# A change to a kernel

A Trainium2 kernel in Tile for eight cores. Each change is traced through the code before it is run; then its result is given, and at the end why.

## The inputs

From the reference program:

~~~python
kernel_name = 'mk_prb_d1_jaxref_r8_948615'
~~~

The reference program's inputs, by name, type and shape, before any split over the cores:

~~~text
L0_attn_x: bfloat16 [8, 512, 128]
L0_attn_Wq: bfloat16 [128, 128]
L0_attn_Wk: bfloat16 [128, 128]
L0_attn_Wv: bfloat16 [128, 128]
L0_ffn_gate_w: bfloat16 [32, 128]
L0_ffn_e_bias: bfloat16 [32]
L0_ffn_up_w: bfloat16 [32, 64, 128]
L0_ffn_down_w: bfloat16 [32, 128, 64]
L0_ffn_shared_up_w: bfloat16 [256, 128]
L0_ffn_shared_down_w: bfloat16 [128, 256]
~~~

## The kernel

This version passes the check below.

~~~python
import math
import numpy as np
import concourse.bass as bass
import concourse.tile as tile
from concourse import mybir
from concourse.masks import make_identity
from concourse.libnrt import (
    PhysicalAddress,
    get_dma_mask_from_physical,
    logical_to_physical_core_id,
)
F32 = mybir.dt.float32
BF16 = mybir.dt.bfloat16
AF = mybir.ActivationFunctionType
ALU = mybir.AluOpType
AX = mybir.AxisListType
ENG = mybir.EngineType
P = 128
NC_ = 4
H = 16
HD = 8
E = 32
NEG = -3.0e38
def input_shard_spec():
    return {"L0_attn_x": (("core_a", "core_b", "hbm"), None, None)}
def _tables():
    p = np.arange(P)
    mask = ((p % 64) // HD)[:, None] == np.arange(8)[None, :]
    theta = 1.0 / 10000.0 ** (np.arange(0, HD, 2, dtype=np.float64) / HD)
    ang = np.arange(8, dtype=np.float64)[:, None] * theta[None, :]
    g = np.concatenate(
        [(np.cos(ang) + np.sin(ang)) ** 2, (np.cos(ang) - np.sin(ang)) ** 2], axis=1
    ) / math.sqrt(HD)
    rope = np.tile(g, (1, H)).T
    tab = np.concatenate([rope[:, :, None], rope[:, :, None] * mask[:, None, :]], axis=2)
    return np.concatenate([tab.reshape(P, 72), mask], axis=1).astype(np.float32)
def kernel(tc, ins, outs):
    nc = tc.nc
    x = ins["L0_attn_x"]
    out = outs[0]
    tab_np = _tables()
    tab_d = nc.inline_tensor(tab_np, name="tabt")
    from contextlib import ExitStack
    with ExitStack() as st:
        cp = st.enter_context(tc.sbuf_pool(name="const", bufs=1))
        wp = st.enter_context(tc.sbuf_pool(name="work", bufs=3))
        pp = st.enter_context(tc.psum_pool(name="ps", bufs=1))
        def T(shape, dt, name):
            return cp.tile(shape, dt, name=name)
        pieces = [(0, 3), (3, 4)]
        recv = [T([P, 8, hi - lo, P], BF16, f"recv{lo}") for lo, hi in pieces]
        cc = st.enter_context(
            tc.collective(
                replica_groups=[list(range(8))],
                shared_outs=[r[:] for r in recv],
                sems=len(pieces),
            )
        )
        ms = tc.manual_schedule(engines={ENG.PE, ENG.Activation, ENG.DVE, ENG.Pool})
        ms.__enter__()
        identt = T([P, P], BF16, "ident")
        make_identity(nc, identt[:])
        ident = identt[:]
        cen = T([P, P], BF16, "cen")
        nc.gpsimd.tensor_scalar(cen[:], identt[:], 1.0 / P, None, ALU.subtract)
        vaug = T([P, NC_, H, HD + 1], BF16, "vaug")
        nc.gpsimd.memset(vaug[:, :, :, HD : HD + 1], 1.0)
        xs = T([P, NC_, P], BF16, "xs")
        nc.sync.dma_start(out=xs[:], in_=x[0].rearrange("(p c) d -> p c d", c=NC_))
        nc.scalar.preload_act_table_set("natural_log_exp_and_others")
        wk = T([P, P], BF16, "wk")
        wq = T([P, P], BF16, "wq")
        wv = T([P, P], BF16, "wv")
        nc.scalar.dma_start(out=wk[:], in_=ins["L0_attn_Wk"][:, :])
        nc.sync.dma_start(out=wq[:], in_=ins["L0_attn_Wq"][:, :])
        tab = T([P, 80], F32, "tab")
        nc.scalar.dma_start(out=tab[:], in_=tab_d[:, :])
        gw = T([E, P], BF16, "gw")
        nc.sync.dma_start(out=gw[:], in_=ins["L0_ffn_gate_w"][:, :])
        up = T([P, 16, P], BF16, "up")
        nc.sync.dma_start(
            out=up[:], in_=ins["L0_ffn_up_w"].rearrange("e i h -> (e i) h").rearrange("(p a) h -> p a h", a=16)
        )
        nc.scalar.dma_start(out=wv[:], in_=ins["L0_attn_Wv"][:, :])
        su = T([P, 2, P], BF16, "su")
        nc.sync.dma_start(out=su[:], in_=ins["L0_ffn_shared_up_w"].rearrange("(p b) h -> p b h", b=2))
        dn = T([P, E, 64], BF16, "dn")
        nc.sync.dma_start(out=dn[:], in_=ins["L0_ffn_down_w"].rearrange("e h i -> h e i"))
        pid = nc.gpsimd.partition_id()
        rm = T([P, 9], F32, "rm")
        nc.gpsimd.tensor_copy(rm[:], tab[:, bass.ds(pid * 9, 9)])
        mask = T([P, 8, P], BF16, "mask")
        for lo in (4, 0):
            nc.gpsimd.tensor_copy(
                mask[:, lo : lo + 4, :], tab[:, 72 + lo : 76 + lo].unsqueeze(2).to_broadcast([P, 4, P])
            )
        eb = T([P, E], BF16, "eb")
        sd = T([P, 2 * P], BF16, "sd")
        KT = T([P, NC_ * P], BF16, "KT")
        KZ = T([P, 2, NC_ * P], BF16, "KZ")
        nc.vector.memset(KZ[64:128, 0, :], 0.0)
        nc.vector.memset(KZ[0:64, 1, :], 0.0)
        eps = T([P, 1], F32, "eps")
        nc.vector.memset(eps[:], 1e-5)
        def psum(tag, shape, dt, bufs):
            return pp.tile(shape, dt, tag=tag, name=tag, bufs=bufs)
        def tmp_ps(shape, dt):
            return psum("u", shape, dt, 2)
        st6 = T([P, NC_, 6], F32, "st6")
        mv = T([P, NC_, 2], F32, "mv")
        lnv = T([P, NC_], F32, "lnv")
        rstd = T([P, NC_], F32, "rstd")
        xn = T([P, NC_, P], BF16, "xn")
        def xn_chunk(c, eng=nc.vector):
            eng.tensor_scalar(
                xn[:, c, :], xs[:, c, :], mv[:, c, 0:1], rstd[:, c : c + 1], ALU.subtract, ALU.mult
            )
        def rstd_of(lo, hi):
            nc.scalar.activation(lnv[:, lo:hi], mv[:, lo:hi, 1], AF.Ln, bias=eps[:])
            nc.scalar.activation(rstd[:, lo:hi], lnv[:, lo:hi], AF.Exp, scale=-0.5)
        nc.vector.bn_stats(st6[:, 0, :], xs[:, 0, :])
        nc.vector.bn_aggr(mv[:, 0, :], st6[:, 0, :])
        rstd_of(0, 1)
        for c in range(1, NC_):
            nc.vector.bn_stats(st6[:, c, :], xs[:, c, :])
        xn_chunk(0)
        for c in range(1, NC_):
            nc.vector.bn_aggr(mv[:, c, :], st6[:, c, :])
        xT_ps = tmp_ps([P, NC_, P], BF16)
        for c in range(NC_):
            nc.tensor.transpose(xT_ps[:, c, :], xs[:, c, :], ident)
        wT_ps = psum("y", [P, 2, P], BF16, 1)
        wT = T([P, 3, P], BF16, "wT")
        for j, w in enumerate((wk, wq)):
            nc.tensor.transpose(wT_ps[:, j, :], w[:], ident)
        xT = T([P, NC_ * P], BF16, "xT")
        nc.scalar.copy(xT[:], xT_ps[:].rearrange("p c t -> p (c t)"))
        nc.vector.tensor_copy(wT[:, 0:2, :], wT_ps[:])
        xnT = T([P, NC_ * P], BF16, "xnT")
        QT = T([P, NC_, P], BF16, "QT")
        Qm = [T([P, 8, P], BF16, f"Qm{c}") for c in range(NC_)]
        def trans(ps, lo, hi):
            for c in range(lo, hi):
                nc.tensor.transpose(ps[:, c - lo, :], xn[:, c, :], ident)
        def proj(j, lo, hi, ps):
            nc.tensor.matmul(ps[:], wT[:, j, :], xnT[:, lo * P : hi * P], start=True, stop=True)
        def masks(eng, c, lo, hi):
            n = hi - lo
            eng.tensor_tensor(
                Qm[c][:, lo:hi, :],
                QT[:, c, :].unsqueeze(1).to_broadcast([P, n, P]),
                mask[:, lo:hi, :],
                ALU.mult,
            )
        units = [(c, kt, jj) for c in range(NC_) for kt in range(NC_) for jj in range(2)]
        NU = len(units)
        full_rows = set(range(4, 12))
        s_t = {}
        p_t = {}
        o_t = {}
        tn = [None] * NC_
        def QK(n):
            if n >= NU:
                return
            c, kt, jj = units[n]
            s_t[n] = psum("s", [P, 2, 512], F32, 2)
            for k in range(2):
                lo, hi = (0, P) if n in full_rows else (64 * k, 64 * k + 64)
                kcol = slice(kt * P, (kt + 1) * P)
                nc.tensor.matmul(
                    s_t[n][:, k, :],
                    KZ[:, k, kcol] if n in full_rows else KT[lo:hi, kcol],
                    Qm[c][lo:hi, 4 * jj : 4 * jj + 4].rearrange("p i q -> p (i q)"),
                    start=True, stop=True,
                )
        def EXP(n):
            p_t[n] = wp.tile([P, 8, P], BF16, tag="pt", name="pt", bufs=6)
            nc.scalar.activation(
                p_t[n][:].rearrange("p i q -> p (i q)"), s_t[n][:].rearrange("p a b -> p (a b)"), AF.Exp
            )
        def PV(n):
            c, kt, jj = units[n]
            if n % 8 == 0:
                o_t[c] = psum("o", [P, H, HD + 1], F32, 1)
            o_ps = o_t[c]
            for k in range(8):
                h = 8 * (k // 4) + 4 * jj + k % 4
                nc.tensor.matmul(
                    o_ps[:, h, :], p_t[n][:, k, :], vaug[:, kt, h, :],
                    start=(n % 8 == 0 and k == 0), stop=(n % 8 == 7 and k == 7), skip_group_check=True,
                )
            if n % 8 == 7:
                rd = wp.tile([P, H], F32, tag="rd", name="rd")
                nc.vector.reciprocal(rd[:], o_ps[:, :, HD])
                tn[c] = T([P, H, HD], F32, f"tn{c}")
                nc.vector.tensor_tensor(
                    tn[c][:], o_ps[:, :, 0:HD], rd[:].unsqueeze(2).to_broadcast([P, H, HD]), ALU.mult
                )
        upT = T([P, 16, P], BF16, "upT")
        dnT = T([P, 16, P], BF16, "dnT")
        shT = T([P, 4, P], BF16, "shT")
        dflat = dn[:].rearrange("p e i -> p (e i)").rearrange("p (q a) -> p a q", a=16)
        sdv = sd[:].rearrange("p (q b) -> p b q", b=2)
        def wtrans(which, g, copy, defer=None, tp=None):
            n = 8 if g < 2 else 4
            if tp is None:
                tp = tmp_ps([P, n, P], BF16)
            for k in range(n):
                if g < 2:
                    src = dflat[:, 8 * g + k, :] if which else up[:, 8 * g + k, :]
                else:
                    src = sdv[:, k - 2, :] if k >= 2 else su[:, k, :]
                nc.tensor.transpose(tp[:, k, :], src, ident)
            if copy is None:
                return tp
            if g < 2:
                copy((dnT if which else upT)[:, 8 * g : 8 * g + 8, :], tp[:])
            else:
                copy(shT[:], tp[:])
        B3 = [P, NC_, E]
        G = NC_ * 8
        lg = T(B3, F32, "lg")
        en = T(B3, F32, "en")
        sc = T(B3, F32, "sc")
        sq = T(B3, F32, "sq")
        scb = T(B3, F32, "scb")
        mx = T([P, G, 2], F32, "mx")
        sm = T([P, G, 2], F32, "sm")
        gs = T([P, NC_, 8], F32, "gs")
        gT = T([P, E], BF16, "gT")
        gch = T([P, E], BF16, "gch")
        gcl = T([P, E], BF16, "gcl")
        gsf = gs[:].rearrange("p c g -> p (c g)")
        g2 = T([P, G], F32, "g2")
        top = T([P, NC_, 8], F32, "top")
        rep = T([P, NC_, 8], F32, "rep")
        gm = T([P, NC_, 8], F32, "gm")
        msc = T(B3, F32, "msc")
        etop = T([P, NC_, 8], F32, "etop")
        erep = T(B3, F32, "erep")
        wsel = T(B3, F32, "wsel")
        ws = T([P, NC_], F32, "ws")
        wr = T([P, NC_], F32, "wr")
        cm4 = T([P, NC_, E, 4], BF16, "cm4")
        C = T([P, NC_ * P], BF16, "C")
        V = nc.vector
        def r_gate():
            gT_ps = psum("o", [P, E], BF16, 1)
            nc.tensor.transpose(gT_ps[:], gw[:], ident[0:E, 0:E])
            V.tensor_copy(gT[:], gT_ps[:])
            gc_ps = psum("o", [P, E], F32, 1)
            nc.tensor.matmul(gc_ps[:], cen[:], gT[:], start=True, stop=True)
            V.tensor_copy(gch[:], gc_ps[:])
            V.tensor_tensor(gcl[:], gc_ps[:], gch[:], ALU.subtract)
        def r_logits():
            lg_ps = psum("o", [P, NC_, E], F32, 1)
            for c in range(NC_):
                xc = xT[:, c * P : (c + 1) * P]
                nc.tensor.matmul(lg_ps[:, c, :], xc, gch[:], start=True, stop=False)
                nc.tensor.matmul(lg_ps[:, c, :], xc, gcl[:], start=False, stop=True)
            V.tensor_tensor(lg[:], lg_ps[:], rstd[:].unsqueeze(2).to_broadcast(B3), ALU.mult)
            V.tensor_scalar(lg[:], lg[:], -80.0, None, ALU.max)
        def r_act():
            nc.scalar.activation(en[:], lg[:], AF.Exp, scale=-1.0)
            nc.scalar.activation(en[:], en[:], AF.Ln, bias=1.0)
            nc.scalar.activation(sc[:], en[:], AF.Exp, scale=-1.0)
        def r_sq():
            nc.scalar.activation(sq[:], en[:], AF.Exp, scale=-0.5)
        def r1():
            V.tensor_tensor(scb[:], sc[:], eb[:].unsqueeze(1).to_broadcast(B3), ALU.add)
        v4 = scb[:].rearrange("p c (g t w) -> p (c g) t w", t=2, w=2)
        def r2():
            V.tensor_tensor(mx[:], v4[:, :, :, 0], v4[:, :, :, 1], ALU.max)
            V.tensor_tensor(sm[:], v4[:, :, :, 0], v4[:, :, :, 1], ALU.add)
        def r3():
            V.tensor_tensor(gsf, mx[:, :, 0], mx[:, :, 1], ALU.add)
            V.tensor_tensor(g2[:], sm[:, :, 0], sm[:, :, 1], ALU.max)
        def r4():
            V.tensor_tensor(gsf, gsf, g2[:], ALU.max)
        def r5():
            for c in range(NC_):
                V.max(top[:, c, :], gs[:, c, :])
            V.memset(top[:, :, 4:8], NEG)
        def r6():
            for c in range(NC_):
                V.match_replace(rep[:, c, :], top[:, c, :], gs[:, c, :], NEG)
        def r8():
            V.scalar_tensor_tensor(
                msc[:].rearrange("p c (g w) -> p (c g) w", w=4),
                rep[:].rearrange("p c g -> p (c g)").unsqueeze(2).to_broadcast([P, G, 4]),
                NEG,
                scb[:].rearrange("p c (g w) -> p (c g) w", w=4),
                ALU.is_equal,
                ALU.mult,
            )
        def r9():
            for c in range(NC_):
                V.max(etop[:, c, :], msc[:, c, :])
            V.memset(etop[:, :, 6:8], NEG)
        def r10():
            for c in range(NC_):
                V.match_replace(erep[:, c, :], etop[:, c, :], msc[:, c, :], NEG)
        def r11():
            V.scalar_tensor_tensor(
                cm4[:].rearrange("p c e w -> p (c e) w"),
                erep[:].rearrange("p c e -> p (c e)").unsqueeze(2).to_broadcast([P, NC_ * E, 4]),
                NEG,
                sq[:].rearrange("p c e -> p (c e)").unsqueeze(2).to_broadcast([P, NC_ * E, 4]),
                ALU.is_equal,
                ALU.mult,
            )
            C_ps = tmp_ps([P, NC_, P], BF16)
            for c in range(NC_):
                nc.tensor.transpose(C_ps[:, c, :], cm4[:, c].rearrange("p e w -> p (e w)"), ident)
            return C_ps
        def r12(C_ps):
            V.tensor_copy(C[:], C_ps[:].rearrange("p c t -> p (c t)"))
        def r13():
            V.scalar_tensor_tensor(wsel[:], erep[:], NEG, sc[:], ALU.is_equal, ALU.mult)
            V.reduce_sum(ws[:], wsel[:], axis=AX.X)
            V.tensor_scalar(ws[:], ws[:], 1e-20, 1.0 / 2.5, ALU.add, ALU.mult)
            V.reciprocal(wr[:], ws[:])
        y_box = []
        r_box = {}
        xsh = T([P, NC_, P], F32, "xsh")
        def y_start():
            y_ps = psum("y", [P, NC_, P], F32, 1)
            nc.tensor.matmul(
                y_ps[:].rearrange("p c d -> p (c d)"), ident, xs[:].rearrange("p c d -> p (c d)"),
                start=True, stop=False, skip_group_check=True,
            )
            y_box.append(y_ps)
        def moe_up(a, defer=None):
            u = tmp_ps([P, 512], F32)
            w = upT[:, a, :] if a < 16 else shT[:, a - 16, :]
            nc.tensor.matmul(u[:], w, xnT[:], start=True, stop=True)
            r = wp.tile([P, 512], BF16, tag="r", name="r")
            h = wp.tile([P, 512], BF16, tag="h", name="h", bufs=5)
            r_box[a] = h
            def rest():
                if a < 16:
                    V.scalar_tensor_tensor(r[:], u[:], 0.0, C[:], ALU.max, ALU.mult)
                else:
                    V.tensor_scalar(r[:], u[:], 0.0, None, ALU.max)
                nc.gpsimd.tensor_tensor(h[:], r[:], r[:], ALU.mult)
            rest()
        def moe_down(a):
            h = r_box[a]
            w = dnT[:, a, :] if a < 16 else shT[:, a - 14, :]
            if a == 0:
                y_box.append(psum("y", [P, NC_, P], F32, 1))
            for c in range(NC_):
                nc.tensor.matmul(
                    y_box[-1][:, c, :], h[:, c * P : (c + 1) * P], w,
                    start=(a == 0 and c == 0), stop=(a in (15, 17) and c == NC_ - 1), skip_group_check=True,
                )
            if a == 17:
                V.tensor_copy(xsh[:], y_box[0][:])
        vcopy, acopy = nc.vector.tensor_copy, nc.scalar.copy
        t_ps = tmp_ps([P, 1, P], BF16)
        trans(t_ps, 0, 1)
        acopy(xnT[:, 0:P], t_ps[:, 0, :])
        rstd_of(1, 4)
        xn_chunk(3, nc.gpsimd)
        nc.gpsimd.dma_start(
            out=eb[:], in_=ins["L0_ffn_e_bias"].rearrange("(o e) -> o e", o=1).to_broadcast([P, E])
        )
        nc.gpsimd.dma_start(out=sd[:], in_=ins["L0_ffn_shared_down_w"][:, :])
        r_gate()
        k0_ps = psum("s", [P, P], F32, 2)
        proj(0, 0, 1, k0_ps)
        q0a_ps = psum("s", [P, P], F32, 2)
        proj(1, 0, 1, q0a_ps)
        q0_ps = tmp_ps([P, P], F32)
        proj(1, 0, 1, q0_ps)
        acopy(KT[:, 0:P], k0_ps[:])
        for i in range(3):
            nc.scalar.mul(Qm[0][:, i, :], q0a_ps[:], rm[:, 1 + i : 2 + i])
        nc.vector.tensor_scalar(Qm[0][:, 3, :], q0_ps[:], rm[:, 4:5], None, ALU.mult)
        xn_chunk(1)
        xn_chunk(2)
        QK(0)
        r_logits()
        nc.vector.tensor_scalar(QT[:, 0, :], q0_ps[:], rm[:, 0:1], None, ALU.mult)
        masks(nc.gpsimd, 0, 4, 8)
        t_ps = tmp_ps([P, 4, P], BF16)
        trans(t_ps, 1, 4)
        nc.tensor.transpose(t_ps[:, 3, :], wv[:], ident)
        vcopy(xnT[:, P:], t_ps[:, 0:3, :].rearrange("p c t -> p (c t)"))
        vcopy(wT[:, 2, :], t_ps[:, 3, :])
        up0_ps = wtrans(0, 0, None, tp=psum("y", [P, 8, P], BF16, 1))
        k_ps = tmp_ps([P, 3 * P], F32)
        proj(0, 1, 4, k_ps)
        vcopy(KT[:, P:], k_ps[:])
        v_ps = tmp_ps([P, NC_, P], F32)
        for c in range(NC_):
            nc.tensor.matmul(v_ps[:, c, :], xnT[:, c * P : (c + 1) * P], wT[:, 2, :], start=True, stop=True)
        vcopy(vaug[:, :, :, 0:HD], v_ps[:].rearrange("p c (h d) -> p c h d", d=HD))
        for k in range(2):
            nc.gpsimd.tensor_copy(KZ[64 * k : 64 * k + 64, k, :], KT[64 * k : 64 * k + 64, :])
        QK(1)
        def q_rest():
            q_ps = tmp_ps([P, 3 * P], F32)
            proj(1, 1, 4, q_ps)
            nc.vector.tensor_scalar(
                QT[:, 1:4, :].rearrange("p c t -> p (c t)"), q_ps[:], rm[:, 0:1], None, ALU.mult
            )
            masks(nc.gpsimd, 1, 0, 8)
        mine = [T([P, hi - lo, P], BF16, f"mine{lo}") for lo, hi in pieces]
        def finish(c):
            V.tensor_tensor(mine[c // 3][:, c % 3, :], tn[c][:].rearrange("p h d -> p (h d)"), z[:, c, :], ALU.add)
        C_box = []
        dn0 = []
        up1 = []
        extras = {
            0: [r_act],
            1: [r1, r2, lambda: vcopy(upT[:, 0:8, :], up0_ps[:]), r3, q_rest],
            2: [r_sq, r4, r5, lambda: dn0.append(wtrans(1, 0, None, tp=psum("y", [P, 8, P], BF16, 1)))],
            3: [r6, r8, lambda: up1.append(wtrans(0, 1, None))],
            4: [r9, r10],
            5: [],
            6: [
                lambda: C_box.append(r11()),
                lambda: vcopy(dnT[:, 0:8, :], dn0[0][:]),
                lambda: r12(C_box[0]),
                lambda: vcopy(upT[:, 8:16, :], up1[0][:]),
            ],
            7: [lambda: wtrans(0, 2, vcopy), y_start, lambda: moe_up(16)],
            8: [lambda: moe_up(17), lambda: moe_up(0)],
            9: [lambda: moe_down(16), lambda: moe_up(1), r13],
            10: [lambda: moe_down(17), lambda: moe_up(2)],
            11: [lambda: wtrans(1, 1, vcopy), lambda: moe_down(0)],
            12: [lambda: masks(nc.vector, 2, 0, 8), lambda: moe_down(1)],
            20: [lambda: masks(nc.vector, 3, 0, 8)],
        }
        up_steps = [11, 12, 13, 14, 15, 16, 17, 18, 19, 20, 22, 23, 25]
        for a, n in zip(range(3, 16), up_steps):
            extras.setdefault(n, []).append(lambda a=a: moe_up(a))
        for a, n in zip(range(2, 16), [12] + [n + 2 for n in up_steps]):
            extras.setdefault(n, []).append(lambda a=a: moe_down(a))
        for n in range(NU):
            EXP(n)
            QK(n + 2)
            PV(n)
            for f in extras.get(n, []):
                f()
            if n == NU - 4:
                z = T([P, NC_, P], F32, "z")
                for c in range(NC_):
                    V.scalar_tensor_tensor(
                        z[:, c, :], y_box[-1][:, c, :], wr[:, c : c + 1], xsh[:, c, :], ALU.mult, ALU.add
                    )
                for c in range(3):
                    finish(c)
        finish(3)
        ms.__exit__(None, None, None)
        outv = out.rearrange("r (p c) d -> p r c d", c=NC_)
        for arm in tc.SwitchCoreId([ENG.Pool, ENG.SP], n=512):
            me = arm.logical % 8
            base = arm.logical - me
            phys = [logical_to_physical_core_id(base + r, arm.node_id_4) for r in range(8)]
            assert phys[me] == arm.pa.phys, (phys, me, arm.pa.phys)
            dmas = [get_dma_mask_from_physical(phys[r], phys[0]) for r in range(8)]
            if me:
                pa = PhysicalAddress.from_phys(phys[0], node_id=arm.node_id_4)
                for i in range(len(pieces)):
                    cc.remote_dma(
                        recv[i][:, me], mine[i][:], remote_sem=cc.sems[i],
                        pid=pa.pnc, routing_id=pa.rid, dma_engine_mask=dmas[me],
                    )
            else:
                cc.wait_entry_barrier(synchronizes=[r[:] for r in recv])
                for i, (lo, hi) in enumerate(pieces):
                    nc.sync.dma_start(out=outv[:, 0, lo:hi, :], in_=mine[i][:])
                    cc.wait_inc(
                        cc.sems[i], sum(bin(dmas[r]).count("1") for r in range(1, 8)), acquire=[recv[i][:]]
                    )
                    nc.sync.dma_start(out=outv[:, 1:, lo:hi, :], in_=recv[i][:, 1:])
~~~

## The check

Each version is built for the chip and then run in the instruction-level simulator with its race detector on. The run must end, and the outputs must be finite and agree with the reference within bounds. A version can fail by a data race, a semaphore race, a deadlock, NaN or inf, wrong values, a read of memory that it has not written, or a refusal by the build. The simulator fills memory that was never written with NaN and refuses most reads of bytes that still belong to an earlier tile. Tile gives a tile its slot at its first write; tiles of one tag take their slots in the order in which the code first writes them, while other ready work may be reordered; a deadlock over slots is found when the kernel is built. The race detector takes semaphore waits and drains, with what follows from them, as order. Queue order serves between TensorE's matmuls and transposes, except in the row-tile case below; on another engine it does not order a compute instruction's write after an earlier compute instruction's read, whatever the distance. It also counts as data races, when nothing orders them, two engines on one PSUM bank and 32-partition quadrant, reads included; two matmuls from different row tiles of one tiling mode into one bank and quadrant; and two Pool instructions in which different Q7 cores both read or both write the same 16 partitions, the cores being counted from each operand's start partition. A wait on an engine's compute instruction covers its earlier compute instructions. Most reads of SBUF or PSUM bytes last written under another tensor's name are refused, padding included.

## Change 1, to the kernel above

~~~diff
--- before.py
+++ after.py
@@ -356,6 +356,68 @@
                 )
             if a == 17:
                 V.tensor_copy(xsh[:], y_box[0][:])
+        aq = T([P, 1], F32, "aq")
+        ak = T([P, 1], F32, "ak")
+        pr = T([P, 1], BF16, "pr")
+        bmax = T([1, 1], F32, "bmax")
+        flag = T([1, 1], mybir.dt.int32, "flag")
+        def g_abs(dst, src, eng):
+            eng.tensor_reduce(dst[:], src, axis=AX.X, op=ALU.max, apply_absolute_value=True)
+        def g_flag():
+            nc.gpsimd.tensor_tensor(pr[:], aq[:], ak[:], ALU.mult)
+            b_ps = tmp_ps([1, 16], F32)
+            for k in range(2):
+                r = slice(64 * k, 64 * k + 64)
+                nc.tensor.matmul(b_ps[:, 8 * k : 8 * k + 8], pr[r, :], mask[r, :, 0], start=True, stop=True)
+            V.reduce_max(bmax[:], b_ps[:], axis=AX.X)
+            V.tensor_scalar(flag[:], bmax[:], 70.0, None, ALU.is_le)
+        def guarded_attention(in_s, in_p, done_q, done_c):
+            sc_ps = in_s[0]
+            qs = T([P, 8, P], BF16, "qs")
+            mxs = T([P, 1], F32, "mxs")
+            pn = T([P, 512], BF16, "pn")
+            ptn = T([P, NC_, P], BF16, "ptn")
+            rds = T([P, H], F32, "rds")
+            slow = T([P, H, HD], F32, "slow")
+            ov = sc_ps[:, 1, 0 : H * (HD + 1)].rearrange("p (h e) -> p h e", h=H)
+            for c in range(NC_):
+                V.tensor_tensor(qs[:], QT[:, c, :].unsqueeze(1).to_broadcast([P, 8, P]), mask[:], ALU.mult)
+                for h in range(H):
+                    r = slice(64 * (h // 8), 64 * (h // 8) + 64)
+                    nc.tensor.matmul(sc_ps[:, 0, :], qs[r, h % 8, :], KT[r, :], start=True, stop=True)
+                    V.reduce_max(mxs[:], sc_ps[:, 0, :], axis=AX.X)
+                    V.tensor_scalar(mxs[:], mxs[:], -1.0, None, ALU.mult)
+                    nc.scalar.activation(pn[:], sc_ps[:, 0, :], AF.Exp, bias=mxs[:])
+                    t_ps = tmp_ps([P, NC_, P], BF16)
+                    for k in range(NC_):
+                        nc.tensor.transpose(t_ps[:, k, :], pn[:, k * P : (k + 1) * P], ident)
+                    V.tensor_copy(ptn[:], t_ps[:])
+                    for k in range(NC_):
+                        nc.tensor.matmul(
+                            ov[:, h, :], ptn[:, k, :], vaug[:, k, h, :],
+                            start=(h == 0 and k == 0), stop=(h == H - 1 and k == NC_ - 1), skip_group_check=True,
+                        )
+                V.reciprocal(rds[:], ov[:, :, HD])
+                V.tensor_tensor(
+                    slow[:], ov[:, :, 0:HD], rds[:].unsqueeze(2).to_broadcast([P, H, HD]), ALU.mult
+                )
+                V.tensor_tensor(xs[:, c, :], xs[:, c, :], slow[:].rearrange("p h d -> p (h d)"), ALU.add)
+            V.memset(vaug[:, :, :, 0:HD], 0.0)
+            V.memset(QT[:], 0.0)
+            for c in done_q:
+                V.memset(Qm[c][:], 0.0)
+            for t in in_p:
+                V.memset(t[:], 1.0)
+            for t in in_s:
+                V.memset(t[:], 0.0)
+            for c in done_c:
+                V.memset(tn[c][:], 0.0)
+        def guard_if(*state):
+            ok = nc.values_load(
+                flag[0:1, 0:1], engines=(ENG.PE, ENG.Activation, ENG.DVE, ENG.Pool), min_val=0, max_val=1
+            )
+            with tc.If(ok == 0):
+                guarded_attention(*state)
         vcopy, acopy = nc.vector.tensor_copy, nc.scalar.copy
         t_ps = tmp_ps([P, 1, P], BF16)
         trans(t_ps, 0, 1)
@@ -425,8 +487,9 @@
                 lambda: r12(C_box[0]),
                 lambda: vcopy(upT[:, 8:16, :], up1[0][:]),
             ],
-            7: [lambda: wtrans(0, 2, vcopy), y_start, lambda: moe_up(16)],
-            8: [lambda: moe_up(17), lambda: moe_up(0)],
+            5: [lambda: g_abs(aq, QT[:].rearrange("p c t -> p (c t)"), V), lambda: g_abs(ak, KT[:], V), g_flag],
+            7: [lambda: wtrans(0, 2, vcopy), lambda: moe_up(16)],
+            8: [y_start, lambda: moe_up(17), lambda: moe_up(0)],
             9: [lambda: moe_down(16), lambda: moe_up(1), r13],
             10: [lambda: moe_down(17), lambda: moe_up(2)],
             11: [lambda: wtrans(1, 1, vcopy), lambda: moe_down(0)],
@@ -444,6 +507,8 @@
             PV(n)
             for f in extras.get(n, []):
                 f()
+            if n == 7:
+                guard_if([s_t[8], s_t[9]], [], [0, 1], [0])
             if n == NU - 4:
                 z = T([P, NC_, P], F32, "z")
                 for c in range(NC_):
~~~

### Trace

1. Hunks in order.
 - Hunk 1 adds SBUF tiles `aq`, `ak`, `pr`, `bmax`, `flag`. It also adds `g_abs` (a DVE reduce) and `g_flag` (Pool multiply, two matmuls into a `[1, 16]` F32 tile of PSUM tag "u", DVE max and compare). `guarded_attention` is added on `s_t` tiles, tag "u" and new SBUF tiles, and `guard_if` holds a register load and a `tc.If`.
 - Hunk 2 adds a second key `5` to `extras` and moves `y_start` from step 7 to the head of step 8.
 - Hunk 3 calls `guard_if([s_t[8], s_t[9]], [], [0, 1], [0])` after the extras of n = 7.

2. Does the duplicate key drop work? The literal holds `5: []` first and the three-entry list later. Python keeps the later value, so step 5 runs `g_abs(aq, ...)`, `g_abs(ak, ...)`, `g_flag`. No other key is lost, and the `setdefault` appends begin at step 11.

3. Are the operands of `g_abs` written? `QT[:, 0, :]` is written before the loop and `QT[:, 1:4, :]` in `q_rest` at n = 1. `KT[:, 0:P]` comes from `acopy` and `KT[:, P:]` from `vcopy`, both before the loop. Each reduce takes 128 x 512 bf16 to `[P, 1]` F32. All four writers precede n = 5 and Tile supplies the semaphores across engines, so nothing unwritten is read.

4. `nc.gpsimd.tensor_tensor(pr[:], aq[:], ak[:], ALU.mult)` has only SBUF operands, which Pool may use. Both inputs and the output start at partition 0, so each Q7 core handles its own 16 partitions. `pr` is bf16 and so is `mask`, so the matmul dtypes agree.

5. The matmuls of `g_flag`, run by hand:
 - k = 0: r = 0:64, stationary `pr[0:64, :]` (K = 64, M = 1), moving `mask[0:64, :, 0]` (8 columns, step 128), output `b_ps[0:1, 0:8]`.
 - k = 1: r = 64:128, stationary `pr[64:128, :]`, moving `mask[64:128, :, 0]`, output `b_ps[0:1, 8:16]`.

 Both operands of each matmul start at the same partition, 0 or 64. The output is 64 bytes in one partition, so one bank and quadrant 0. `start=True` on k = 1 clears the bits of k = 0's columns but not their data, and no later matmul accumulates there, so the sums would survive arithmetically.

6. Are the two matmuls of step 5 ordered? They use 64 rows each, at row positions 0 and 64: two row tiles of one tiling mode. They write the same bank and the same quadrant. The Trainium skill's PSUM page says that different row tiles may not access one PSUM bank at the same time and that software must keep them apart; such writes raise the collision error or give silently wrong sums. Disjoint columns do not help, because the conflict goes by bank and quadrant.

 What stands between them? The loop body is a single `nc.tensor.matmul`. k = 1 reads `pr` and `mask`, which k = 0 read too, and needs nothing that k = 0 produced. No other engine touches `b_ps` until `V.reduce_max(bmax[:], b_ps[:], axis=AX.X)` after both. The pair has queue order alone, and queue order does not serve across row tiles of one tiling mode. Tile adds no wait here, since it leaves two TensorE instructions to queue order. This is a data race on every schedule, and it does not depend on the value of `flag`.

7. For comparison, `QK` outside `full_rows` also uses 64-row halves, but writes `s_t[n][:, k, :]` of a `[P, 2, 512]` F32 tile. Each k there covers 2048 bytes, a bank of its own. `b_ps` has no such separation, so the finding of step 6 stands.

8. Slots of tag "u" around step 5: up1 (allocated at n = 3, evacuated at n = 6), `b_ps` (n = 5), `C_ps` (n = 6). `C_ps` is written before up1's `vcopy` in DVE order. With allocation from free slots, `C_ps` takes the slot that `b_ps` leaves once `reduce_max` ends. That reduce needs only the two matmuls, and is queued before `r11`, so no cycle arises. Under a strict rotation `C_ps` would need up1's slot, whose copy follows `r12`; the allocator works from a free pool, which closes the question.

9. `V.reduce_max` and `V.tensor_scalar(flag[:], bmax[:], 70.0, None, ALU.is_le)`: one PSUM input in the first, SBUF only in the second, int32 out. `flag` is written before `values_load` reads it. The four engines in `engines=` are the ones that the guarded body uses. How the builder treats an `If` within the manual schedule is not shown.

10. At n = 7, `QK(n + 2)` has already made `s_t[9]`, and `s_t[8]` was made at n = 6. `EXP(8)` and `EXP(9)` come after the `If`, so both tiles are live and hold the two slots of tag "s". `tn[0]` was set by `PV(7)`, so `done_c = [0]` indexes a real tile.

11. Inside `guarded_attention`, heads 7 and 8 use rows 0:64 and 64:128 into the same bank `sc_ps[:, 0, :]`. Here the question of step 6 closes differently. Head 8's matmul must wait for the `reduce_max` and `activation` that read head 7's result, and those waited for head 7's matmul. Semaphores therefore order that pair. The branch's `ov` lies in `sc_ps[:, 1, ...]`, another bank, and its matmuls use all 128 rows.

12. If the branch runs, `xs` gains the slow result while `vaug`'s value columns, `QT`, `Qm[0]`, `Qm[1]` and `tn[0]` become zero. `Qm[2]` and `Qm[3]` are built from the zeroed `QT` at steps 12 and 20. The ones column of `vaug` stays at 1.0, so later denominators are not zero.

13. Moving `y_start` to step 8 puts its read of `xs` after the `If`, and `moe_down(16)` at step 9 still finds `y_box[-1]`. The earlier tile of tag "y", `dn0`, is evacuated at n = 6. Nothing breaks there.

14. Weighing: the only certain fault is step 6, two unordered matmuls from row tiles 0 and 64 into one bank and quadrant at n = 5. It is reached before the guard and whatever branch is taken. The unseen part is the builder's handling of the conditional block, which gives no printed ground for a refusal. The forecast is a reported data race on `b_ps`.

Verdict before the run: it fails with a data race (chance of passing: 7 in 100).

### Result

The version failed with a data race.

~~~text
concourse.bass_interp.WorkerRaceCondition: Worker process crashed during simulation: 1 (exit code 1), 2 (exit code 1), 3 (exit code 1), 4 (exit code 1), 5 (exit code 1), 6 (exit code 1), 7 (exit code 1), 8 (exit code 1)
Worker 1 raised bass_rust.PsumBankConflict: PSUM bank conflict (core 0): PE WRITE(u_429) and the earlier PE WRITE(u_429) both use PSUM bank 0, partitions 0-31, and nothing orders them: the earlier instruction is PE instruction #238 and engine PE is only synchronized with PE instructions through #164. PSUM collision: two Tensor Engine matmuls from different row tiles (stationary operands at SBUF partitions 0 and 64, tiling mode 64x32) write the same PSUM bank quadrant (partitions 0-0 and 0-0) without ordering. The PE array runs different row tiles of one tiling mode concurrently; on trn2 this i [cut]
Prior Instruction I-430 :  PE Matmult out=[dt.float32@u_429_set:[[16, 1], [1, 8]]] in=[dt.bfloat16@mask_142_set:[[1024, 64], [128, 8]], dt.bfloat16@pr_216_set:[[1, 64], [1, 1]]] start_tensor_calc=True stop_tensor_calc=True tile_size=(64, 32) tile_position=(0, 0) ldweights=False  layer=timed_kernel
Current Instruction I-431 :  PE Matmult out=[dt.float32@u_429_set+8:[[16, 1], [1, 8]]] in=[dt.bfloat16@mask_142_set+65536:[[1024, 64], [128, 8]], dt.bfloat16@pr_216_set+64:[[1, 64], [1, 1]]] start_tensor_calc=True stop_tensor_calc=True tile_size=(64, 32) tile_position=(64, 0) ldweights=False  update:S[PE_88]+=10 layer=timed_kernel
Prior Instruction Traceback:
File "kernel.py", line 509, in kernel
f()
File "kernel.py", line 371, in g_flag
nc.tensor.matmul(b_ps[:, 8 * k : 8 * k + 8], pr[r, :], mask[r, :, 0], start=True, stop=True)
~~~

## Trying a fix

Step 6 of the trace found this fault. I-430 and I-431 are its k = 0 and k = 1 matmuls, at tile positions (0, 0) and (64, 0), into `u_429`, bank 0. Zero-padded columns of `pr` let both use all 128 rows while the sixteen per-head sums stay separate.

~~~diff
--- before.py
+++ after.py
@@ -359,5 +359,5 @@
         aq = T([P, 1], F32, "aq")
         ak = T([P, 1], F32, "ak")
-        pr = T([P, 1], BF16, "pr")
+        pr = T([P, 2], BF16, "pr")
         bmax = T([1, 1], F32, "bmax")
         flag = T([1, 1], mybir.dt.int32, "flag")
@@ -365,9 +365,11 @@
             eng.tensor_reduce(dst[:], src, axis=AX.X, op=ALU.max, apply_absolute_value=True)
         def g_flag():
-            nc.gpsimd.tensor_tensor(pr[:], aq[:], ak[:], ALU.mult)
+            V.memset(pr[:], 0.0)
+            for k in range(2):
+                r = slice(64 * k, 64 * k + 64)
+                V.tensor_tensor(pr[r, k : k + 1], aq[r, :], ak[r, :], ALU.mult)
             b_ps = tmp_ps([1, 16], F32)
             for k in range(2):
-                r = slice(64 * k, 64 * k + 64)
-                nc.tensor.matmul(b_ps[:, 8 * k : 8 * k + 8], pr[r, :], mask[r, :, 0], start=True, stop=True)
+                nc.tensor.matmul(b_ps[:, 8 * k : 8 * k + 8], pr[:, k : k + 1], mask[:, :, 0], start=True, stop=True)
             V.reduce_max(bmax[:], b_ps[:], axis=AX.X)
             V.tensor_scalar(flag[:], bmax[:], 70.0, None, ALU.is_le)
~~~

Both matmuls now start at partition 0 with 128 rows, so queue order serves. The zero half of each column adds nothing, leaving the sums and the limit 70.0 unchanged. PSUM stays at eight banks; `pr` grows by two bytes per partition. The products move to DVE, so no Pool instruction starts at partition 64 here. The remaining risk is a fault beyond the old stop, in `values_load`, the `If`, or the guarded body. Chance of passing: 76 in 100.

The patched version passed the check.

The run confirms that the patched version passes in the simulator; it was not run on a chip. The patch cures the fault: neither matmul of `g_flag` uses a 64-row tile, and no wait between them was added. It gives up the single Pool product of `aq` and `ak`, which becomes a `V.memset` and two DVE products. The pass does not show whether the guarded branch was taken.

## Why change 1 failed

The deciding rule is on the Trainium skill's PSUM page: matmuls from different row tiles of one tiling mode may not write one PSUM bank and quadrant unordered, and queue order does not serve there. Before the change nothing needed protecting here, since `g_flag` and its tile did not exist.

The fault is not the simulator's alone. For such writes the page reports error 1004, measured at four or more fp32 columns per matmul, and each of these has 8; this kernel on a chip is not run.

The trace in hindsight. The forecast of the trace was right, and step 6 decided it, with the shapes from step 5.

The patched version keeps the same sequence of tag "u" tiles, builds and passes, which bears out step 8's finding of no cycle.

Step 9 is wrong that the four engines in `engines=` are the ones that the guarded body uses: `guarded_attention` issues work only on PE, Activation and DVE, and nothing on Pool. The verdict did not rest on this. Step 9 also left the builder's treatment of `tc.If` open. The failing version was already built and simulated as far as `g_flag`, so the builder accepts the `If`; the pass adds that the run also gets beyond it. Steps 11 and 12 describe a branch that no printed output shows taken.

To carry over. When a change adds matmuls from different row tiles of one tiling mode (here 64-row operands at partitions 0 and 64), check that their outputs fall in different PSUM banks or quadrants, or that a semaphore wait or an explicit drain orders them; disjoint columns of one bank are not enough. Otherwise let both use the same rows, as the patch does with all 128.
